# A change to a kernel

A Trainium2 kernel in Tile for eight cores. Each change is traced through the code before it is run; then its result is given, and at the end why.

## The inputs

From the reference program:

~~~python
kernel_name = 'mk_pixart_seq_d1_seqx_r2_af0890'
~~~

The reference program's inputs, by name, type and shape, before any split over the cores:

~~~text
x: bfloat16 [16, 100, 512]
cond_1024: bfloat16 [16, 512]
ctx_1024: bfloat16 [16, 722, 512]
L0_xcond_W_mod: bfloat16 [512, 3072]
L0_xcond_b_mod: bfloat16 [3072]
L0_xcond_W_qkv: bfloat16 [512, 1536]
L0_xcond_b_qkv: bfloat16 [1536]
L0_xcond_W_proj: bfloat16 [512, 512]
L0_xcond_b_proj: bfloat16 [512]
L0_xcond_W_qc: bfloat16 [512, 512]
L0_xcond_b_qc: bfloat16 [512]
L0_xcond_W_kvc: bfloat16 [512, 1024]
L0_xcond_b_kvc: bfloat16 [1024]
L0_xcond_W_cproj: bfloat16 [512, 512]
L0_xcond_b_cproj: bfloat16 [512]
L0_xcond_W_mlp1: bfloat16 [512, 2048]
L0_xcond_b_mlp1: bfloat16 [2048]
L0_xcond_W_mlp2: bfloat16 [2048, 512]
L0_xcond_b_mlp2: bfloat16 [512]
~~~

## The kernel

This version passes the check below.

~~~python
from contextlib import ExitStack
import concourse.bass as bass
import concourse.tile as tile
from concourse import mybir
from concourse.masks import make_identity
BF = mybir.dt.bfloat16
F32 = mybir.dt.float32
AF = mybir.ActivationFunctionType
ALU = mybir.AluOpType
P = "L0_xcond_"
NB = 2
T = 100
S = 722
H = 512
C = 4
SCALE = 32.0 ** -0.5
KT = 122
NKT = 6
KROWS = [122, 122, 122, 122, 122, 112]
EPS = 1e-6
I32 = mybir.dt.int32
RSQRT_MAGIC = 0x5F3759DF
SUM_MAX = 2.0 ** 40
SYNC = mybir.DependencyInfo(mybir.DependencyClass.Sync, mybir.DependencyReason.DATA)
def input_shard_spec():
    m = ("core_a", "core_b", "hbm")
    return {
        "x": (m, None, None),
        P + "W_mod": (None, m),
        P + "b_mod": (m,),
        "ctx_1024": (m, None, None),
    }
ACT_T = [[True, True, True], [False, True, False]]
ACT_K = [[False, True] * 4, [False] * 8]
ACT_V = [[False] * 6, [False] * 6]
ORDER = """
cols1 x_T1 cols1 x_stat1 x_T1 x_T0 x_stat0 x_T0 ctx_T00 x_stat1 centre0 ctx_T00 x_stat0 ctx_stat00 x_rstd
centre0 ctx_stat00 mod1_4 fold0 ctx_T02 ctx_stat05 x_rstd x_apply0 centre0 ctx_T02 ctx_T04 centre0 centre0
centre0 x_mod0 x_apply1 ctx_T04 x_mod0 x_mod1 x_mod1 k001 ctx_stat05 ctx_stat04 ctx_stat03 k001 k010
ctx_stat04 ctx_stat03 ctx_stat02 ctx_stat02 mod1_16 ctx_stat01 self_q1 k010 ctx_stat01 ctx_rstd0 self_q1
self_q0 ctx_rstd0 ctx_rstd0 self_k0 self_q0 self_k0 self_v0 self_v0 self_scores0 self_scores0 cols2 fold0
cols2 self_scores0 fold0 self_v1 fold1 x2_base0 ctx_stat11 x_base0 x_base0 ctx_stat11 self_attn0 x_base1
self_v1 x_base1 self_attn0 self_k1 ctx_stat14 self_attn0 self_k1 k000 ctx_stat14 ctx_stat15 x2_base1
self_attn0 self_attn0 self_scores1 self_scores1 centre1 k000 ctx_stat15 self_scores1 ctx_stat13 k020
ctx_stat12 centre1 k020 centre1 self_attn1 k030 self_attn1 ctx_stat13 ctx_stat12 ctx_stat10 centre1 self_proj0
self_attn1 k030 k011 self_attn1 self_attn1 centre1 self_proj0 self_proj1 k011 self_proj0 ln20 centre1
ctx_stat10 ctx_rstd1 ctx_rstd1 ln20 self_proj1 ctx_rstd1 ln20 ln20 ln20 v00 ln20 ln20 ln20 ln20 k021 v00
cross_q0 k021 self_proj1 ln21 cross_q0 k031 cs00 k031 cs00 v01 cs00 v02 v01 cs03 ctx_T10 v02 cs03 cs03 v03
ctx_T10 ln21 v03 cs01 ln21 cs01 ln21 ln21 pv00 ctx_T12 ln21 cs01 v05 ctx_T12 pv01 v05 cs04 ln21 cs04 ctx_T14
v04 cs04 ctx_T14 k101 ln21 v04 k101 cs05 cs05 k100 ln21 cross_q1 cs05 k100 cross_q1 k110 cs02 k130 k110 cs02
cs02 k130 k120 k121 k120 cs11 k111 k121 cs11 cs11 v10 k111 cs10 v10 cs10 k131 cs10 v14 k131 cs15 v14 cs15 v12
cs15 v12 v11 cs13 pv02 v11 cs13 pv03 cs13 pv04 pv05 cross_norm0 cs12 cross_norm0 fold1 fold1 v13 cross_norm0
cross_norm0 x1_base0 cs12 cross_out0 cs12 v13 x1_base1 cross_out0 pv10 cs14 cs14 ln30 v15 cs14 ln30 v15 ln30
pv11 pv12 ln30 pv13 ln30 ln30 ln30 pv14 x2_base0 ln30 pv15 ln30 ln30 ln30 cross_norm1 ln30 ln30 mlp1_01
cross_norm1 cross_norm1 cross_norm1 cross_out1 mlp1_01 mlp1_01 mlp1_01 mlp1_01 cross_out1 ln31 mlp1_00 ln31
mlp1_00 ln31 ln31 mlp1_00 mlp1_00 mlp1_00 mlp1_02 mlp1_02 mlp1_02 ln31 mlp1_02 ln31 mlp1_02 ln31 mlp1_03 ln31
x2_base1 ln31 ln31 ln31 mlp1_10 mlp1_03 mlp1_03 mlp1_03 mlp1_03 mlp1_10 mlp1_11 mlp1_10 mlp1_10 mlp1_10 flag
flag flag OPEN GUARD mlp2_00 mlp1_11 mlp1_11 mlp1_11 mlp1_13 mlp1_11 mlp2_00 mlp1_12 mlp1_13 mlp1_13 mlp2_00
mlp1_13 mlp1_13 mlp1_12 mlp2_00 mlp1_12 mlp1_12 mlp1_12 mlp2_00 mlp2_10 mlp2_00 mlp2_10 mlp2_10 mlp2_10
mlp2_00 mlp2_10 mlp2_10 send10 mlp2_11 mlp2_00 mlp2_00 mlp2_00 send00 mlp2_11 mlp2_11 mlp2_11 mlp2_11 mlp2_11
send11
""".split()
class InOrder:
    def __init__(self, tc, eng):
        self._tc, self._eng = tc, eng
    def __getattr__(self, name):
        f = getattr(self._eng, name)
        def call(*a, **k):
            return self._tc.keep_in_program_order(f(*a, **k))
        return call
def kernel(tc, ins, outs):
    nc = tc.nc
    out = outs[0]
    with ExitStack() as st:
        W = st.enter_context(tc.tile_pool(name="w", bufs=1))
        sb = st.enter_context(tc.tile_pool(name="sb", bufs=2))
        ps_s = st.enter_context(tc.tile_pool(name="ps_s", bufs=2, space=bass.MemoryType.PSUM))
        ps_x = st.enter_context(tc.tile_pool(name="ps_x", bufs=2, space=bass.MemoryType.PSUM))
        ps_a = st.enter_context(tc.tile_pool(name="ps_a", bufs=1, space=bass.MemoryType.PSUM))
        body(nc, tc, ins, out, W, sb, ps_s, ps_x, ps_a)
def body(nc, tc, ins, out, W, sb, ps_s, ps_x, ps_a):
    PE, ACT, DVE, POOL, q = (InOrder(tc, e) for e in (nc.tensor, nc.scalar, nc.vector, nc.gpsimd, nc.sync))
    def wt(shape, name, dt=BF, tag=None):
        return W.tile(shape, dt, name=name, tag=tag or name)
    def st(shape, name, dt=BF, tag=None, bufs=None):
        kw = {"bufs": bufs} if bufs else {}
        return sb.tile(shape, dt, name=name, tag=tag or name, **kw)
    def xps(shape, name, dt=F32):
        return ps_x.tile(shape, dt, name=name, tag="x")
    def sps(shape, name, dt=F32):
        return ps_s.tile(shape, dt, name=name, tag="s")
    nc.scalar.preload_act_table_set("natural_log_exp_and_others")
    x_nat = wt([T, NB, H], "x_nat")
    w_mod = wt([128, C, 3 * 128], "w_mod")
    w_qkv = wt([128, C, 3 * H], "w_qkv")
    w_proj = wt([128, C, H], "w_proj")
    w_qc = wt([128, C, H], "w_qc")
    w_kvc = [wt([128, C, H], "w_kc"), wt([128, C, H], "w_vc")]
    w_cproj = wt([128, C, H], "w_cproj")
    w_1 = wt([128, C, 4 * H], "w_1")
    w_2 = wt([128, 4 * C, H], "w_2")
    ctx_nat = [wt([KT, NKT, H], f"ctx_nat{b}") for b in range(NB)]
    ident = wt([128, 128], "ident")
    rows = [wt([67, 128], "rows0"), wt([12, 128], "rows1"), wt([36, 128], "rows2")]
    rmap = {}
    fill = [0, 0, 0]
    def wsrc(n):
        return ins[P + n].rearrange("(k p) n -> p k n", p=128)
    def row_loads(i, eng, names):
        for n in names:
            src = ins["cond_1024"].rearrange("b (k d) -> (b k) d", d=128) if n == "c" else \
                ins[P + n].rearrange("(k d) -> k d", d=128)
            if n == "b_kvc":
                src = src[C:2 * C, :]
            k = src.shape[0]
            r = fill[i]
            eng.dma_start(out=rows[i][r:r + k, :], in_=src)
            rmap[n] = (i, r)
            fill[i] += k
    def ctx_load(b, part):
        src, dst = ins["ctx_1024"][b], ctx_nat[b]
        if part == 0:
            q.dma_start(out=dst[:, 0:2, :], in_=src[0:2 * KT, :].rearrange("(t p) d -> p t d", p=KT))
        else:
            q.dma_start(out=dst[:, 2:5, :], in_=src[2 * KT:5 * KT, :].rearrange("(t p) d -> p t d", p=KT))
            q.dma_start(out=dst[0:KROWS[5], 5, :], in_=src[5 * KT:S, :])
    make_identity(nc, ident[:])
    row_loads(0, q, ("c",))
    row_loads(0, ACT, ("b_mod",))
    row_loads(1, ACT, ("b_qkv",))
    q.dma_start(out=w_mod[:], in_=wsrc("W_mod"))
    ctx_load(0, 0)
    q.dma_start(out=x_nat[:], in_=ins["x"].rearrange("b t d -> t b d"))
    q.dma_start(out=w_kvc[0][:], in_=wsrc("W_kvc")[:, :, 0:H])
    ctx_load(0, 1)
    def late_loads(after):
        g = q.dma_start(out=w_qkv[:, :, 0:2 * H], in_=wsrc("W_qkv")[:, :, 0:2 * H])
        tc.add_manual_dep(g.ins, after.ins.name, SYNC, reason="exchange first")
        q.dma_start(out=w_qkv[:, :, 2 * H:3 * H], in_=wsrc("W_qkv")[:, :, 2 * H:3 * H])
        q.dma_start(out=w_proj[:], in_=wsrc("W_proj"))
        row_loads(2, q, ("b_proj", "b_qc", "b_cproj", "b_mlp1", "b_mlp2", "b_kvc"))
        q.dma_start(out=w_qc[:], in_=wsrc("W_qc"))
        q.dma_start(out=w_kvc[1][:], in_=wsrc("W_kvc")[:, :, H:2 * H])
        ctx_load(1, 0)
        ctx_load(1, 1)
        q.dma_start(out=w_cproj[:], in_=wsrc("W_cproj"))
        q.dma_start(out=w_1[:], in_=wsrc("W_mlp1"))
        q.dma_start(out=w_2[:], in_=wsrc("W_mlp2"))
    ones32 = wt([128, 32], "ones32")
    DVE.memset(ones32[:], 1.0)
    onesH = wt([128, 128], "onesH")
    DVE.memset(onesH[:], 1.0 / H)
    eps_t = wt([128, 1], "eps_t", F32)
    DVE.memset(eps_t[:], EPS)
    warm = wt([128, H], "warm")
    DVE.memset(warm[:], 0.0)
    def ps_a_tile(name, tag):
        return ps_a.tile([128, 512], F32, name=name, tag=tag)
    def pe_warm(n):
        ps = ps_a_tile("warm_ps", "acc")
        for _ in range(n):
            PE.matmul(ps[:], lhsT=onesH[:], rhs=warm[:], start=True, stop=True)
    colt = [None] * 3
    def to_cols(i):
        n = rows[i].shape[0]
        cp = xps([128, n], f"cols_ps{i}", BF)
        PE.transpose(cp[:], rows[i][:], ident[0:n, 0:n])
        colt[i] = wt([128, n], f"cols{i}", F32)
        DVE.tensor_copy(out=colt[i][:], in_=cp[:])
    def col(n, k=0, cnt=1):
        i, r = rmap[n]
        return colt[i][:, r + k:r + k + cnt]
    def bcast(v, n=T):
        return v.unsqueeze(2).to_broadcast([128, v.shape[1], n])
    def mm4(ps, w, c0, rhs):
        for k in range(C):
            PE.matmul(ps, lhsT=w[:, k, c0:c0 + 128], rhs=rhs(k), start=(k == 0), stop=(k == C - 1))
    def proj_one(w, c0, rhs, name):
        ps = xps([128, C, T], name)
        for m in range(C):
            mm4(ps[:, m, :], w, c0 + m * 128, lambda k: rhs[:, k, :])
        return ps
    def layernorm_T(dst, xb, name, newton=False):
        sq = st([128, C, T], name + "sq", tag="lnsq")
        DVE.tensor_tensor(out=sq[:], in0=xb, in1=xb, op=ALU.mult)
        yield
        ps = xps([128, 2, T], name + "ps")
        for i, s_ in enumerate((xb, sq)):
            for k in range(C):
                PE.matmul(ps[:, i, :], lhsT=onesH[:], rhs=s_[:, k, :], start=(k == 0), stop=(k == C - 1))
        yield
        msq = st([128, T], name + "msq", F32, tag="lnmsq")
        ACT.activation(out=msq[:], in_=ps[:, 0, :], func=AF.Square)
        yield
        m = st([128, T], name + "m", tag="lnm")
        DVE.tensor_copy(out=m[:], in_=ps[:, 0, :])
        yield
        rs = st([128, T], name + "rs", tag="lnrs")
        if newton:
            DVE.scalar_tensor_tensor(out=msq[:], in0=ps[:, 1, :], scalar=EPS, in1=msq[:], op0=ALU.add, op1=ALU.subtract)
            y = st([128, T], name + "y", F32, tag="nwy")
            t = st([128, T], name + "t", F32, tag="nwt")
            DVE.tensor_scalar(out=t[:].bitcast(I32), in0=msq[:].bitcast(I32), scalar1=1, scalar2=None,
                              op0=ALU.arith_shift_right)
            DVE.tensor_scalar(out=y[:].bitcast(I32), in0=t[:].bitcast(I32), scalar1=-1.0, scalar2=float(RSQRT_MAGIC),
                              op0=ALU.mult, op1=ALU.add)
            for i in range(2):
                DVE.tensor_tensor(out=t[:], in0=y[:], in1=y[:], op=ALU.mult)
                DVE.scalar_tensor_tensor(out=t[:], in0=t[:], scalar=-0.5, in1=msq[:], op0=ALU.mult, op1=ALU.mult)
                DVE.scalar_tensor_tensor(out=(rs if i else y)[:], in0=t[:], scalar=1.5, in1=y[:], op0=ALU.add,
                                         op1=ALU.mult)
            yield
        else:
            DVE.tensor_tensor(out=msq[:], in0=ps[:, 1, :], in1=msq[:], op=ALU.subtract)
            yield
            ACT.activation(out=msq[:], in_=msq[:], func=AF.Ln, bias=eps_t[:])
            yield
            ACT.activation(out=rs[:], in_=msq[:], func=AF.Exp, scale=-0.5)
            yield
        DVE.tensor_tensor(out=dst, in0=xb, in1=m[:].unsqueeze(1).to_broadcast([128, C, T]), op=ALU.subtract)
        yield
        DVE.tensor_tensor(out=dst, in0=dst, in1=rs[:].unsqueeze(1).to_broadcast([128, C, T]), op=ALU.mult)
    def score_mm(dst, q_, k, k0, rows_, g, j):
        PE.matmul(dst, lhsT=k[32 * j:32 * j + 32, g, k0:k0 + rows_], rhs=q_[32 * j:32 * j + 32, g],
                  start=True, stop=True)
    def sum_mm(sm, p, rows_, first, last):
        for j in range(4):
            PE.matmul(sm[32 * j:32 * j + 32, 0:C * T], lhsT=ones32[0:rows_, :], rhs=p[0:rows_, j, :],
                      start=first, stop=last, skip_group_check=True, tile_position=(0, 32 * j))
    def pv_mm(acc, p, v, rows_, first, last):
        for g in range(C):
            for j in range(4):
                h = 4 * g + j
                PE.matmul(acc[32 * j:32 * j + 32, g * T:(g + 1) * T],
                          lhsT=v[0:rows_, h * 32:(h + 1) * 32], rhs=p[0:rows_, j, g * T:(g + 1) * T],
                          start=(first and g == 0), stop=last, skip_group_check=True,
                          tile_position=(0, 32 * j))
    def pv_norm(acc, sm, dst, name, n):
        rc = st([128, C * T], name + "rc", F32, tag="rc")
        ACT.activation(out=rc[:], in_=sm[:, 0:C * T], func=AF.Ln)
        yield
        ACT.activation(out=rc[:], in_=rc[:], func=AF.Exp, scale=-1.0)
        yield
        DVE.tensor_tensor(out=dst, in0=acc[:, 0:C * T].rearrange("p (c t) -> p c t", c=C),
                          in1=rc[:].rearrange("p (c t) -> p c t", c=C), op=ALU.mult)
        yield
        j = st([128, C * T], name + "j", tag="junk")
        DVE.scalar_tensor_tensor(out=j[:], in0=sm[:, 0:C * T], scalar=1.0, in1=rc[:], op0=ALU.mult, op1=ALU.add,
                                 accum_out=chk[:, n:n + 1])
    pe_warm(6)
    to_cols(0)
    sil = wt([128, 64], "sil", F32)
    ACT.activation(out=sil[:], in_=col("c", 0, 64), func=AF.Exp, scale=-1.0)
    DVE.tensor_scalar(out=sil[:], in0=sil[:], scalar1=1.0, scalar2=None, op0=ALU.add)
    DVE.reciprocal(out=sil[:], in_=sil[:])
    silb = wt([128, 16, C], "silb")
    DVE.tensor_tensor(out=silb[:].rearrange("p b k -> p (b k)"), in0=sil[:], in1=col("c", 0, 64), op=ALU.mult)
    pe_warm(4)
    mod_ps = xps([128, 3, 16], "mod_ps")
    for m in range(3):
        for k in range(C):
            PE.matmul(mod_ps[:, m, :], lhsT=w_mod[:, k, m * 128:(m + 1) * 128], rhs=silb[:, :, k],
                      start=(k == 0), stop=(k == C - 1))
    mod_s = wt([128, 8, 3, NB], "mod_s", F32)
    for m in range(3):
        mod_done = DVE.tensor_scalar(
            out=mod_s[:, :, m, :], in0=mod_ps[:, m, :].rearrange("p (s b) -> p s b", b=NB),
            scalar1=col("b_mod", m), scalar2=None, op0=ALU.add)
    late_loads(mod_done)
    modT = wt([128, 24, NB], "modT", F32)
    mod_v = modT[:].rearrange("p (r m) b -> p r (m b)", r=8)
    with tc.collective(replica_groups=[list(range(8))], shared_outs=[mod_v], sems=1) as cc:
        (recv,) = cc.sems
        inc = cc.remote_dma_broadcast_einops(mod_v, mod_s[:].rearrange("p s m b -> p s (m b)"), remote_sem=recv,
                                             rearrange="R p S f -> S p R f")
        cc.wait_inc(recv, inc, acquire=[mod_v])
    def per_b(shape, name, dt=BF, tag=None):
        return [wt(shape, f"{name}{b}", dt, f"{tag}{b}" if tag else None) for b in range(NB)]
    xn = per_b([T, H], "xn")
    xm = per_b([128, C, T], "xm")
    qT = per_b([128, C, T], "qT")
    kT = per_b([128, C, T], "kT")
    vS = per_b([T, H], "vS")
    pS = per_b([T, 4, C * T], "pS")
    xT = per_b([128, C, T], "xT")
    xbase = per_b([128, C, T], "xbase")
    x1 = per_b([128, C, T], "x1_")
    xq = per_b([128, C, T], "xq")
    qcT = per_b([128, C, T], "qcT")
    ctxT = per_b([128, C, S], "ctxT")
    KcT = per_b([128, C, S], "KcT")
    Vc = per_b([KT, NKT, H], "Vc")
    x2 = per_b([128, C, T], "x2_")
    x2g = per_b([128, C, T], "x2g_")
    chk = wt([128, 2 * NB], "chk", F32)
    okj = wt([128, 2 * NB], "okj")
    okn = wt([128, 1], "okn")
    flag = wt([1, 1], "flag", I32)
    xm2 = per_b([128, C, T], "xm2_")
    hT = per_b([128, 16, T], "hT", tag="ctx_nat")
    rsC = per_b([128, NKT], "rsC", F32)
    rsS = per_b([128, NKT], "rsS", F32)
    mvC = per_b([128, NKT, 2], "mvC", F32)
    mvX = wt([128, NB, 2], "mvX", F32)
    rsX = wt([128, NB], "rsX", F32)
    oS, oC, xl = per_b([128, C, T], "oS"), per_b([128, C, T], "oC"), per_b([128, C, T], "xl")
    bias_p = [wt([128, C], "bias_p0", F32), wt([128, C], "bias_p1", F32)]
    x3 = per_b([128, C, T], "x3_")
    PIECES = [1, 2]
    on = [[wt([T, H // PIECES[b]], f"on{b}{i}") for i in range(PIECES[b])] for b in range(NB)]
    accs, acss = [None] * NB, [None] * NB
    pC = [[None] * NKT for _ in range(NB)]
    POOL.memset(mvC[0][:], 1.0)
    POOL.memset(mvC[1][:], 1.0)
    def to_cols_u(i):
        n = rows[i].shape[0]
        cp = xps([128, n], f"cols_ps{i}", BF)
        PE.transpose(cp[:], rows[i][:], ident[0:n, 0:n])
        yield
        DVE.tensor_copy(out=colt[i][:], in_=cp[:])
    def row_stats(mv, src):
        bs = st([128, 6], "bs", F32, bufs=6)
        DVE.bn_stats(out=bs[0:src.shape[0], :], in_=src)
        yield
        DVE.bn_aggr(out=mv[0:src.shape[0], :], in_=bs[0:src.shape[0], :])
    def x_stat(b):
        return row_stats(mvX[:, b, :], x_nat[:, b, :])
    def x_rstd():
        ACT.activation(out=rsX[0:T, :], in_=mvX[0:T, :, 1], func=AF.Ln, bias=eps_t[0:T, :])
        yield
        ACT.activation(out=rsX[0:T, :], in_=rsX[0:T, :], func=AF.Exp, scale=-0.5)
    def x_apply(b):
        DVE.tensor_scalar(out=xn[b][:], in0=x_nat[:, b, :], scalar1=mvX[0:T, b, 0:1], scalar2=rsX[0:T, b:b + 1],
                          op0=ALU.subtract, op1=ALU.mult)
        yield
    def mod_one(s0):
        DVE.tensor_scalar(out=modT[:, s0:s0 + 4, :], in0=modT[:, s0:s0 + 4, :], scalar1=1.0,
                          scalar2=None, op0=ALU.add)
        yield
    def transposed(src, name):
        xp = xps([128, C, T], name, BF)
        for k in range(C):
            PE.transpose(xp[:, k, :], src[:, k * 128:(k + 1) * 128], ident[0:T, 0:T])
        return xp
    def x_T(b):
        xp = transposed(x_nat[:, b, :], f"x_ps{b}")
        yield
        ACT.copy(out=xT[b][:], in_=xp[:])
    def x_mod(b):
        xp = transposed(xn[b], f"xn_ps{b}")
        yield
        for k in range(C):
            if b == 0:
                DVE.tensor_scalar(out=xm[b][:, k, :], in0=xp[:, k, :], scalar1=modT[:, 4 + k, b:b + 1],
                                  scalar2=modT[:, k, b:b + 1], op0=ALU.mult, op1=ALU.add)
            else:
                ACT.activation(out=xm[b][:, k, :], in_=xp[:, k, :], func=AF.Identity,
                               scale=modT[:, 4 + k, b:b + 1], bias=modT[:, k, b:b + 1])
    def self_q(b):
        ps = proj_one(w_qkv, 0, xm[b], f"q_ps{b}")
        yield
        DVE.tensor_tensor(out=qT[b][:], in0=ps[:], in1=bcast(col("b_qkv", 0, 4)), op=ALU.add)
    def self_k(b):
        ps = proj_one(w_qkv, H, xm[b], f"k_ps{b}")
        yield
        ACT.copy(out=kT[b][:], in_=ps[:])
    def self_v(b):
        ps = xps([128, H], f"v_ps{b}")
        for k in range(C):
            PE.matmul(ps[0:T, :], lhsT=xm[b][:, k, :], rhs=w_qkv[:, k, 2 * H:3 * H],
                      start=(k == 0), stop=(k == C - 1))
        yield
        DVE.tensor_copy(out=vS[b][:], in_=ps[0:T, :])
    def scores(dst, name, q_, k_, k0, r, scale):
        pss = [sps([128, 2, 512], f"{name}_{pr}") for pr in range(2)]
        for g in range(C):
            for j in range(4):
                score_mm(pss[j // 2][0:r, j % 2, g * T:(g + 1) * T], q_, k_, k0, r, g, j)
        for pr in range(2):
            yield
            ACT.activation(out=dst[0:r, 2 * pr:2 * pr + 2, :], in_=pss[pr][0:r, :, 0:C * T], func=AF.Exp, scale=scale)
    def self_scores(b):
        return scores(pS[b], f"ss{b}", qT[b], kT[b], 0, T, SCALE)
    def acc_pair(name):
        return (ps_a_tile(f"acc_{name}", "acc"), ps_a_tile(f"sm_{name}", "sm"))
    def self_attn(b):
        acc, sm = acc_pair(f"s{b}")
        sum_mm(sm, pS[b], T, True, True)
        pv_mm(acc, pS[b], vS[b], T, True, True)
        yield
        yield from pv_norm(acc, sm, oS[b][:], f"so{b}", b)
    def fold_bias(i, w, bv, bo):
        r = st([128, C], f"bvr{i}", tag="bvr")
        DVE.tensor_copy(out=r[:], in_=bv())
        yield
        ps = xps([128, C], f"bf_ps{i}")
        for m in range(C):
            mm4(ps[:, m:m + 1], w, m * 128, lambda k: r[:, k:k + 1])
        yield
        DVE.tensor_tensor(out=bias_p[i][:], in0=ps[:], in1=bo(), op=ALU.add)
    def x_base(b):
        gb = st([128, C], f"gb{b}", F32, tag="gb")
        POOL.tensor_tensor(out=gb[:], in0=modT[:, 8:12, b], in1=bias_p[0][:], op=ALU.mult)
        yield
        POOL.tensor_tensor(out=xbase[b][:], in0=xT[b][:], in1=bcast(gb[:]), op=ALU.add)
    def self_proj(b):
        ps = proj_one(w_proj, 0, oS[b], f"pr_ps{b}")
        yield
        g = st([128, C, T], f"xg{b}", tag="xg")
        DVE.tensor_tensor(out=g[:], in0=ps[:], in1=bcast(modT[:, 8:12, b]), op=ALU.mult)
        yield
        DVE.tensor_tensor(out=xq[b][:], in0=g[:], in1=xbase[b][:], op=ALU.add)
    def x1_base(b):
        POOL.tensor_tensor(out=x1[b][:], in0=xq[b][:], in1=bcast(bias_p[1][:]), op=ALU.add)
        yield
    def ln2(b):
        return layernorm_T(xl[b][:], xq[b][:], f"ln2_{b}")
    def cross_q(b):
        ps = proj_one(w_qc, 0, xl[b], f"qc_ps{b}")
        yield
        DVE.tensor_tensor(out=qcT[b][:], in0=ps[:], in1=bcast(col("b_qc", 0, 4)), op=ALU.add)
    def centre(i, engs):
        ps = xps([128, H], f"wm_ps{i}")
        for k in range(C):
            PE.matmul(ps[:], lhsT=onesH[:], rhs=w_kvc[i][:, k, :], start=(k == 0), stop=(k == C - 1))
        yield
        wm = st([128, H], f"wm{i}", tag="wm")
        ACT.copy(out=wm[:], in_=ps[:])
        for k, eng in enumerate(engs):
            yield
            eng.tensor_tensor(out=w_kvc[i][:, k, :], in0=w_kvc[i][:, k, :], in1=wm[:], op=ALU.subtract)
    def ctx_T(b, t2, act=True):
        n = KROWS[t2] + KROWS[t2 + 1]
        ps = xps([128, C, 2 * KT], f"cxT{b}{t2}", BF)
        for t in (t2, t2 + 1):
            r, o = KROWS[t], (t - t2) * KT
            for k in range(C):
                PE.transpose(ps[:, k, o:o + r], ctx_nat[b][0:r, t, k * 128:(k + 1) * 128], ident[0:r, 0:r])
        yield
        dst = ctxT[b][:, :, t2 * KT:t2 * KT + n]
        if act:
            ACT.copy(out=dst, in_=ps[:, :, 0:n])
        else:
            DVE.tensor_copy(out=dst, in_=ps[:, :, 0:n])
    def ctx_stat(b, t):
        return row_stats(mvC[b][:, t, :], ctx_nat[b][0:KROWS[t], t, :])
    def ctx_rstd(b):
        ACT.activation(out=rsC[b][0:KT, :], in_=mvC[b][0:KT, :, 1], func=AF.Ln, bias=eps_t[0:KT, :])
        yield
        ACT.activation(out=rsC[b][0:KT, :], in_=rsC[b][0:KT, :], func=AF.Exp, scale=-0.5)
        yield
        POOL.tensor_scalar(out=rsS[b][0:KT, :], in0=rsC[b][0:KT, :], scalar1=SCALE, scalar2=None, op0=ALU.mult)
    def k_proj(b, m, hf, act):
        ps = xps([128, 361], f"kc{b}{m}{hf}")
        mm4(ps[:], w_kvc[0], m * 128, lambda k: ctxT[b][:, k, hf * 361:(hf + 1) * 361])
        yield
        dst = KcT[b][:, m, hf * 361:(hf + 1) * 361]
        if act:
            ACT.copy(out=dst, in_=ps[:])
        else:
            DVE.tensor_copy(out=dst, in_=ps[:])
    def v_proj(b, t, act):
        r = KROWS[t]
        ps = xps([128, 512], f"vc{b}{t}")
        for k in range(C):
            PE.matmul(ps[0:r, :], lhsT=ctxT[b][:, k, t * KT:t * KT + r], rhs=w_kvc[1][:, k, :],
                      start=(k == 0), stop=(k == C - 1))
        yield
        if act:
            ACT.activation(out=Vc[b][0:r, t, :], in_=ps[0:r, :], func=AF.Copy, scale=rsC[b][0:r, t:t + 1])
        else:
            DVE.tensor_scalar(out=Vc[b][0:r, t, :], in0=ps[0:r, :], scalar1=rsC[b][0:r, t:t + 1], scalar2=None,
                              op0=ALU.mult)
    def cross_scores(b, t):
        pC[b][t] = st([KT, 4, C * T], f"pc{b}{t}", tag="p_cross", bufs=9)
        r = KROWS[t]
        yield from scores(pC[b][t], f"cs{b}{t}", qcT[b], KcT[b], t * KT, r, rsS[b][0:r, t:t + 1])
    def cross_pv(b, t):
        if t == 0:
            accs[b] = acc_pair(f"c{b}")
        acc, sm = accs[b]
        sum_mm(sm, pC[b][t], KROWS[t], t == 0, t == NKT - 1)
        pv_mm(acc, pC[b][t], Vc[b][:, t], KROWS[t], t == 0, t == NKT - 1)
        yield
    def flag_up():
        DVE.tensor_scalar(out=okj[:], in0=chk[:], scalar1=SUM_MAX, scalar2=None, op0=ALU.is_le, op1=ALU.add,
                          accum_out=okn[:])
        yield
        ps = xps([1, 1], "ok_ps")
        PE.matmul(ps[:], lhsT=okn[:], rhs=ones32[:, 0:1], start=True, stop=True)
        yield
        DVE.tensor_scalar(out=flag[:], in0=ps[:], scalar1=128.0 * 2 * NB - 0.5, scalar2=None, op0=ALU.is_lt)
    def cross_norm(b):
        yield from pv_norm(*accs[b], oC[b][:], f"co{b}", NB + b)
    def cross_out(b):
        ps = proj_one(w_cproj, 0, oC[b], f"cp_ps{b}")
        yield
        DVE.tensor_tensor(out=x2[b][:], in0=ps[:], in1=x1[b][:], op=ALU.add)
    def ln3(b):
        yield from layernorm_T(xm2[b][:], x2[b][:], f"ln3_{b}", newton=b == 1)
        for k in range(C):
            yield
            DVE.tensor_scalar(out=xm2[b][:, k, :], in0=xm2[b][:, k, :], scalar1=modT[:, 16 + k, b:b + 1],
                              scalar2=modT[:, 12 + k, b:b + 1], op0=ALU.mult, op1=ALU.add)
    def x2_base(b):
        gm = st([128, C], f"gbm{b}", F32, tag="gbm")
        POOL.tensor_tensor(out=gm[:], in0=modT[:, 20:24, b], in1=col("b_mlp2", 0, 4), op=ALU.mult)
        yield
        POOL.tensor_tensor(out=x2g[b][:], in0=x2[b][:], in1=bcast(gm[:]), op=ALU.add)
    def mlp1(b, i):
        ps = xps([128, C, T], f"m1_{b}{i}")
        for m in range(C):
            mm4(ps[:, m, :], w_1, (i * C + m) * 128, lambda k: xm2[b][:, k, :])
        for m in range(C):
            yield
            c = i * C + m
            ACT.activation(out=hT[b][:, c, :], in_=ps[:, m, :], func=AF.Gelu_apprx_tanh, bias=col("b_mlp1", c))
    def mlp2(b, i):
        n = C // PIECES[b]
        ps = xps([128, n, T], f"m2_{b}{i}")
        for m in range(n):
            if m:
                yield
            for k in range(16):
                PE.matmul(ps[:, m, :], lhsT=w_2[:, k, (i * n + m) * 128:(i * n + m + 1) * 128],
                          rhs=hT[b][:, k, :], start=(k == 0), stop=(k == 15))
        for m in range(n):
            yield
            c = i * n + m
            DVE.scalar_tensor_tensor(out=x3[b][:, c, :], in0=ps[:, m, :], scalar=modT[:, 20 + c, b:b + 1],
                                     in1=x2g[b][:, c, :], op0=ALU.mult, op1=ALU.add)
        yield
        o_ps = sps([128, n * 128], f"o_ps{b}{i}", BF)
        for m in range(n):
            PE.transpose(o_ps[0:T, m * 128:(m + 1) * 128], x3[b][:, i * n + m, :], ident[:])
        yield
        DVE.tensor_copy(out=on[b][i][:], in_=o_ps[0:T, :])
    F = {}
    def key_scale(b):
        row, hi, lo = F["rs_row"], F["rs_hi"], F["rs_lo"]
        for t in range(NKT):
            r = KROWS[t]
            src = rsC[b][0:r, t:t + 1].to_broadcast([r, T])
            DVE.tensor_copy(out=hi[0:r, :], in_=src)
            DVE.tensor_tensor(out=lo[0:r, :], in0=src, in1=hi[0:r, :], op=ALU.subtract)
            ps = xps([128, KT], "rs_ps")
            for i, part in enumerate((hi, lo)):
                PE.matmul(ps[0:T, 0:r], lhsT=part[0:r, :], rhs=ident[0:r, 0:r], start=(i == 0), stop=(i == 1))
            DVE.tensor_copy(out=row[:, t * KT:t * KT + r], in_=ps[0:T, 0:r])
        return row
    def safe_attn(dst, q_, k_, vs, rows_, row):
        n = sum(rows_)
        halves = [(0, n)] if n <= 512 else [(0, n // 2), (n // 2, n // 2)]
        for g in range(C):
            acc = ps_a_tile("safe_acc", "acc")
            for j in range(4):
                s_ps = sps([128, 2, 512], "safe_s")
                s_sb, p, pb = (F[k][:, 0:n] for k in ("s", "p", "pb"))
                pt, m, z = F["pt"], F["m"], F["z"]
                for i, (o, w) in enumerate(halves):
                    PE.matmul(s_ps[0:T, i, 0:w], lhsT=q_[32 * j:32 * j + 32, g, :],
                              rhs=k_[32 * j:32 * j + 32, g, o:o + w], start=True, stop=True)
                    if row is None:
                        DVE.tensor_copy(out=s_sb[:, o:o + w], in_=s_ps[0:T, i, 0:w])
                    else:
                        DVE.tensor_tensor(out=s_sb[:, o:o + w], in0=s_ps[0:T, i, 0:w], in1=row[:, o:o + w], op=ALU.mult)
                DVE.tensor_reduce(out=m[:], in_=s_sb, axis=mybir.AxisListType.X, op=ALU.max)
                DVE.tensor_scalar(out=m[:], in0=m[:], scalar1=-SCALE, scalar2=None, op0=ALU.mult)
                ACT.activation(out=p, in_=s_sb, func=AF.Exp, scale=SCALE, bias=m[:])
                DVE.tensor_reduce(out=z[:], in_=p, axis=mybir.AxisListType.X, op=ALU.add)
                DVE.reciprocal(out=z[:], in_=z[:])
                DVE.tensor_scalar(out=pb, in0=p, scalar1=z[:], scalar2=None, op0=ALU.mult)
                pt_ps = xps([128, len(rows_), T], "safe_pt_ps", BF)
                o = 0
                for t, r in enumerate(rows_):
                    PE.transpose(pt_ps[0:r, t, :], pb[:, o:o + r], ident[0:T, 0:T])
                    DVE.tensor_copy(out=pt[0:r, t, :], in_=pt_ps[0:r, t, :])
                    o += r
                h = 4 * g + j
                for t, r in enumerate(rows_):
                    PE.matmul(acc[32 * j:32 * j + 32, 0:T], lhsT=vs(t)[0:r, h * 32:(h + 1) * 32], rhs=pt[0:r, t, :],
                              start=(t == 0), stop=(t == len(rows_) - 1), skip_group_check=True,
                              tile_position=(0, 32 * j))
            DVE.tensor_copy(out=dst[:, g, :], in_=acc[:, 0:T])
    def redo(b):
        def run(gen):
            for _ in gen:
                pass
        safe_attn(oS[b], qT[b], kT[b], lambda t: vS[b], [T], None)
        for f in (self_proj, x1_base, ln2, cross_q):
            run(f(b))
        safe_attn(oC[b], qcT[b], KcT[b], lambda t: Vc[b][:, t], KROWS, key_scale(b))
        run(cross_out(b))
        for f in (ln3, x2_base):
            if f"{f.__name__}{b}" in begun:
                run(f(b))
        for i in range(4):
            if f"mlp1_{b}{i}" in begun:
                run(mlp1(b, i))
    def guard():
        for n in begun:
            for _ in U[n]:
                pass
        E = mybir.EngineType
        for k, shape, dt, tag in (("rs_row", [T, S], F32, "w_vc"), ("rs_hi", [KT, T], BF, "xn0"),
                                  ("rs_lo", [KT, T], BF, "xn1"), ("s", [T, S], F32, "w_kc"), ("p", [T, S], F32, "w_qkv"),
                                  ("pb", [T, S], BF, "pS0"), ("pt", [KT, NKT, T], BF, "pS1"),
                                  ("m", [T, 1], F32, None), ("z", [T, 1], F32, None)):
            F[k] = wt(shape, "safe_" + k, dt, tag)
        bad = nc.values_load(flag[:], engines=[E.Activation, E.DVE, E.PE, E.Pool], min_val=0, max_val=1)
        with tc.If(bad > 0):
            for b in range(NB):
                redo(b)
    ov = out.rearrange("(r b) t d -> b t r d", b=NB)
    sends = [(b, i) for b in range(NB) for i in range(PIECES[b])]
    every = [wt([T, 8, H // PIECES[b]], f"every{b}{i}", tag=("ctxT0", "ctxT1", "w_mod")[n])
             for n, (b, i) in enumerate(sends)]
    def send(b, i):
        n, w = sends.index((b, i)), H // PIECES[b]
        e, sem = every[n], cc.sems[n]
        inc = cc.remote_dma_broadcast_einops(e[:], on[b][i][:], remote_sem=sem, repeat="R p f -> S p R f")
        cc.wait_inc(sem, inc, acquire=[e[:]])
        nc.sync.dma_start(out=ov[b][:, :, i * w:(i + 1) * w], in_=e[:])
        yield
    U = {}
    def unit(name, gen):
        U[name] = gen
    for i in (1, 2):
        colt[i] = wt([128, rows[i].shape[0]], f"cols{i}", F32)
        unit(f"cols{i}", to_cols_u(i))
    unit("x_rstd", x_rstd())
    for s0 in (4, 16):
        unit(f"mod1_{s0}", mod_one(s0))
    unit("fold0", fold_bias(0, w_proj, lambda: col("b_qkv", 8, 4), lambda: col("b_proj", 0, 4)))
    unit("fold1", fold_bias(1, w_cproj, lambda: col("b_kvc", 0, 4), lambda: col("b_cproj", 0, 4)))
    unit("centre0", centre(0, (DVE, DVE, POOL, POOL)))
    unit("centre1", centre(1, (POOL, POOL, POOL, POOL)))
    for b in range(NB):
        for f in (x_stat, x_apply, x_T, x_mod, self_q, self_k, self_v, self_scores, self_attn, x_base, self_proj,
                  x1_base, ln2, cross_q, ctx_rstd, cross_norm, cross_out, ln3, x2_base):
            unit(f"{f.__name__}{b}", f(b))
        for t in range(NKT):
            unit(f"ctx_stat{b}{t}", ctx_stat(b, t))
            unit(f"v{b}{t}", v_proj(b, t, ACT_V[b][t]))
            unit(f"cs{b}{t}", cross_scores(b, t))
            unit(f"pv{b}{t}", cross_pv(b, t))
        for t in range(0, NKT, 2):
            unit(f"ctx_T{b}{t}", ctx_T(b, t, ACT_T[b][t // 2]))
        for m in range(C):
            for hf in range(2):
                unit(f"k{b}{m}{hf}", k_proj(b, m, hf, ACT_K[b][2 * m + hf]))
            unit(f"mlp1_{b}{m}", mlp1(b, m))
        for i in range(PIECES[b]):
            unit(f"mlp2_{b}{i}", mlp2(b, i))
            unit(f"send{b}{i}", send(b, i))
    unit("flag", flag_up())
    begun = {}
    def step(n):
        if n == "warm":
            return pe_warm(1)
        if n == "GUARD":
            return guard()
        begun[n] = True
        next(U[n], None)
    with ExitStack() as stack:
        for n in ORDER:
            if n == "OPEN":
                cc = stack.enter_context(tc.collective(replica_groups=[list(range(8))], shared_outs=[e[:] for e in every],
                                                       sems=len(sends)))
            else:
                step(n)
~~~

## The check

Each version is built for the chip and then run in the instruction-level simulator with its race detector on. The run must end, and the outputs must be finite and agree with the reference within bounds. A version can fail by a data race, a semaphore race, a deadlock, NaN or inf, wrong values, a read of memory that it has not written, or a refusal by the build. The simulator fills memory that was never written with NaN and refuses most reads of bytes that still belong to an earlier tile. Tile gives a tile its slot at its first write; tiles of one tag take their slots in the order in which the code first writes them, while other ready work may be reordered; a deadlock over slots is found when the kernel is built.

## Change 1, to the kernel above

~~~diff
--- before.py
+++ after.py
@@ -34,31 +34,30 @@
 ACT_K = [[False, True] * 4, [False] * 8]
 ACT_V = [[False] * 6, [False] * 6]
 ORDER = """
-cols1 x_T1 cols1 x_stat1 x_T1 x_T0 x_stat0 x_T0 ctx_T00 x_stat1 centre0 ctx_T00 x_stat0 ctx_stat00 x_rstd
-centre0 ctx_stat00 mod1_4 fold0 ctx_T02 ctx_stat05 x_rstd x_apply0 centre0 ctx_T02 ctx_T04 centre0 centre0
-centre0 x_mod0 x_apply1 ctx_T04 x_mod0 x_mod1 x_mod1 k001 ctx_stat05 ctx_stat04 ctx_stat03 k001 k010
-ctx_stat04 ctx_stat03 ctx_stat02 ctx_stat02 mod1_16 ctx_stat01 self_q1 k010 ctx_stat01 ctx_rstd0 self_q1
-self_q0 ctx_rstd0 ctx_rstd0 self_k0 self_q0 self_k0 self_v0 self_v0 self_scores0 self_scores0 cols2 fold0
-cols2 self_scores0 fold0 self_v1 fold1 x2_base0 ctx_stat11 x_base0 x_base0 ctx_stat11 self_attn0 x_base1
-self_v1 x_base1 self_attn0 self_k1 ctx_stat14 self_attn0 self_k1 k000 ctx_stat14 ctx_stat15 x2_base1
-self_attn0 self_attn0 self_scores1 self_scores1 centre1 k000 ctx_stat15 self_scores1 ctx_stat13 k020
-ctx_stat12 centre1 k020 centre1 self_attn1 k030 self_attn1 ctx_stat13 ctx_stat12 ctx_stat10 centre1 self_proj0
-self_attn1 k030 k011 self_attn1 self_attn1 centre1 self_proj0 self_proj1 k011 self_proj0 ln20 centre1
-ctx_stat10 ctx_rstd1 ctx_rstd1 ln20 self_proj1 ctx_rstd1 ln20 ln20 ln20 v00 ln20 ln20 ln20 ln20 k021 v00
-cross_q0 k021 self_proj1 ln21 cross_q0 k031 cs00 k031 cs00 v01 cs00 v02 v01 cs03 ctx_T10 v02 cs03 cs03 v03
-ctx_T10 ln21 v03 cs01 ln21 cs01 ln21 ln21 pv00 ctx_T12 ln21 cs01 v05 ctx_T12 pv01 v05 cs04 ln21 cs04 ctx_T14
-v04 cs04 ctx_T14 k101 ln21 v04 k101 cs05 cs05 k100 ln21 cross_q1 cs05 k100 cross_q1 k110 cs02 k130 k110 cs02
-cs02 k130 k120 k121 k120 cs11 k111 k121 cs11 cs11 v10 k111 cs10 v10 cs10 k131 cs10 v14 k131 cs15 v14 cs15 v12
-cs15 v12 v11 cs13 pv02 v11 cs13 pv03 cs13 pv04 pv05 cross_norm0 cs12 cross_norm0 fold1 fold1 v13 cross_norm0
-cross_norm0 x1_base0 cs12 cross_out0 cs12 v13 x1_base1 cross_out0 pv10 cs14 cs14 ln30 v15 cs14 ln30 v15 ln30
-pv11 pv12 ln30 pv13 ln30 ln30 ln30 pv14 x2_base0 ln30 pv15 ln30 ln30 ln30 cross_norm1 ln30 ln30 mlp1_01
-cross_norm1 cross_norm1 cross_norm1 cross_out1 mlp1_01 mlp1_01 mlp1_01 mlp1_01 cross_out1 ln31 mlp1_00 ln31
-mlp1_00 ln31 ln31 mlp1_00 mlp1_00 mlp1_00 mlp1_02 mlp1_02 mlp1_02 ln31 mlp1_02 ln31 mlp1_02 ln31 mlp1_03 ln31
-x2_base1 ln31 ln31 ln31 mlp1_10 mlp1_03 mlp1_03 mlp1_03 mlp1_03 mlp1_10 mlp1_11 mlp1_10 mlp1_10 mlp1_10 flag
-flag flag OPEN GUARD mlp2_00 mlp1_11 mlp1_11 mlp1_11 mlp1_13 mlp1_11 mlp2_00 mlp1_12 mlp1_13 mlp1_13 mlp2_00
-mlp1_13 mlp1_13 mlp1_12 mlp2_00 mlp1_12 mlp1_12 mlp1_12 mlp2_00 mlp2_10 mlp2_00 mlp2_10 mlp2_10 mlp2_10
-mlp2_00 mlp2_10 mlp2_10 send10 mlp2_11 mlp2_00 mlp2_00 mlp2_00 send00 mlp2_11 mlp2_11 mlp2_11 mlp2_11 mlp2_11
-send11
+x_T0 ctx_T00 x_T0 x_stat1 ctx_T00 x_T1 x_stat1 x_stat0 x_T1 cols1 x_stat0 cols1 fold0 ctx_stat01 centre0
+x_rstd x_rstd x_apply1 ctx_T02 mod1_4 ctx_stat01 ctx_stat05 centre0 ctx_T02 ctx_stat05 ctx_T04 centre0 mod1_16
+x_apply0 ctx_stat04 ctx_T04 x_mod0 centre0 centre0 x_mod0 x_mod1 x_mod1 centre0 ctx_stat04 k021 ctx_stat00
+ctx_stat00 k031 ctx_stat02 k021 ctx_stat02 self_q1 ctx_stat03 k031 ctx_stat03 ctx_rstd0 self_q0 ctx_rstd0
+self_q1 ctx_rstd0 self_k0 self_q0 self_v0 self_k0 self_v1 self_v0 k011 self_v1 ctx_stat10 k011 self_scores0
+ctx_T10 ctx_stat11 self_scores0 centre1 ctx_T10 self_scores0 ctx_stat14 cols2 centre1 self_attn0 cols2
+ctx_stat11 ctx_stat10 x2_base1 ctx_stat14 centre1 ctx_stat12 fold0 k001 self_attn0 fold0 self_attn0 ctx_stat12
+ctx_stat13 k020 x_base0 k001 centre1 self_attn0 self_k1 k020 x_base0 self_attn0 self_proj0 self_k1 ctx_stat13
+fold1 ctx_stat15 centre1 ctx_T12 self_proj0 ctx_T12 self_scores1 self_proj0 centre1 k030 ln20 ctx_stat15
+ctx_rstd1 ln20 ctx_rstd1 k030 self_scores1 ctx_rstd1 x_base1 ln20 x_base1 ln20 ln20 v02 self_scores1 ln20
+x2_base0 ln20 v05 ln20 v02 ln20 v00 v05 cross_q0 v00 cross_q0 self_attn1 k000 self_attn1 self_attn1 ctx_T14
+k000 cs04 ctx_T14 cs04 k010 self_attn1 v10 cs04 self_attn1 k010 v10 cs00 cs00 v12 cs00 self_proj1 v12
+self_proj1 cs01 cs01 k131 self_proj1 ln21 k121 k131 cs01 ln21 k121 ln21 ln21 cs02 ln21 k101 cs02 ln21 v11 k101
+ln21 ln21 cs02 ln21 k110 v11 k110 cs05 v04 cs05 cs05 cross_q1 v04 cross_q1 cs03 k111 cs03 v14 k111 cs03 k130
+v14 cs13 k130 cs13 k100 v01 cs13 k100 k120 v01 cs14 k120 cs14 v13 cs14 v03 v13 fold1 cs12 fold1 v03 x1_base0
+cs12 pv00 pv01 x1_base1 cs12 pv02 pv03 pv04 pv05 cs10 cross_norm0 v15 cross_norm0 cs10 cross_norm0 cross_norm0
+cross_out0 cs10 v15 cross_out0 cs11 cs11 pv10 ln30 x2_base0 ln30 cs11 ln30 ln30 ln30 cs15 ln30 ln30 pv11 cs15
+pv12 pv13 cs15 pv14 ln30 pv15 ln30 ln30 ln30 cross_norm1 ln30 cross_norm1 ln30 mlp1_03 cross_norm1 cross_norm1
+mlp1_02 flag mlp1_03 mlp1_03 mlp1_03 mlp1_03 mlp1_02 mlp1_02 mlp1_01 mlp1_02 mlp1_02 cross_out1 mlp1_01
+mlp1_01 mlp1_01 mlp1_01 cross_out1 mlp1_00 ln31 x2_base1 ln31 mlp1_00 mlp1_00 ln31 ln31 mlp1_00 ln31 mlp1_00
+ln31 flag OPEN GUARD mlp2_00 mlp2_00 mlp2_00 flag ln31 ln31 ln31 mlp2_00 ln31 ln31 mlp2_00 mlp1_10 mlp2_00
+mlp2_00 mlp2_00 mlp1_10 mlp2_00 mlp1_10 mlp1_13 mlp1_10 mlp2_00 send00 mlp1_10 mlp1_13 mlp1_11 mlp1_13 mlp1_13
+mlp1_13 mlp1_11 mlp1_11 mlp1_12 mlp1_11 mlp1_11 mlp1_12 mlp1_12 mlp1_12 mlp1_12 mlp2_10 mlp2_10 mlp2_10
+mlp2_11 mlp2_10 mlp2_10 mlp2_11 mlp2_11 mlp2_10 send10 mlp2_11 mlp2_11 mlp2_11 send11
 """.split()
 class InOrder:
     def __init__(self, tc, eng):
~~~

### Trace

1. The diff has one hunk, and it replaces the whole `ORDER` string. No unit body, tile, tag or shape changes. What moves is the position of each generator step, so it touches these things:
   - the slot rings: PSUM tag "x" (2 slots), tag "s" (2 slots), tags "acc" and "sm" (1 each), `bs` (6), `p_cross` (9), and the two-slot SBUF tags;
   - the tags reused by later tiles (`ctx_nat0`, `ctx_nat1`, `w_vc`, `ctxT0` and others);
   - the place of `flag` around `OPEN` and `GUARD`;
   - the order of the three sends.

2. Front end: does any reader run ahead of its writer?
   - `x_T0 ctx_T00 x_T0 ... ctx_T00` closes both. `x_stat1` and `x_stat0` each get two steps before `x_rstd x_rstd`.
   - `x_apply1` and then `x_apply0` precede `x_mod0` and `x_mod1`, and `mod1_4` precedes both, so `modT[:, 4 + k, ...]` already holds the 1 + scale value.
   - `cols1` has both steps before `fold0` reads `col("b_qkv", 8, 4)`.

3. `centre0` takes six steps: matmul, copy to `wm`, then four subtractions. The list has it after ctx_stat01, after ctx_stat05, after ctx_T04, twice after x_mod0, and once after x_mod1, which makes six. The next projection is `k021`, so `w_kvc[0]` is fully centred. `k021` reads ctxT[0] columns 361 to 721. `ctx_T02` and `ctx_T04` have both steps done by then, so the columns from 244 to 721 are written.

4. `ctx_rstd0` reads mvC[0] for all six tiles. Pairs 01, 05, 04, 00, 02 and 03 are each closed before it. For b = 1, stats 10, 11 and 14 are open together, then 12, 13 and 15 follow, and `ctx_rstd1` comes after the second step of 15. At most three `bs` tiles are live against `bufs=6`, so no bn_stats waits on a later bn_aggr of the same engine.

5. Can the "x" ring lock? A third live tile could be fatal if the release came later on an in-order engine. The walk of opens and closes:
   - centre0+ctx_T02, then ctx_T04, x_mod0, x_mod1 singly.
   - k021+k031, k031+self_q1, self_q1+self_q0, self_q0+self_k0, self_k0+self_v0, self_v0+self_v1, self_v1+k011.
   - ctx_T10+centre1, centre1+cols2, fold0+k001, k001+k020, k020+self_k1, self_k1+self_proj0, self_proj0+ctx_T12, k030+ln20.
   - v02+v05, v05+v00, v00+cross_q0, k000+ctx_T14, k010+v10, v12+self_proj1, k131+k121, k121+ln21, k101+v11, v11+k110, v04+cross_q1, k111+v14, v14+k130, k100+v01, v01+k120, v13+v03, v03+fold1, v15+cross_out0.
   
   Never more than two are live, and each third open stands after a close in program order. The ring stays acyclic here.

6. Self-attention. `self_scores0` has its three steps and `self_v0` two before the first `self_attn0`. `self_k1` closes before `self_scores1`. `self_attn0` appears five times, and oS[0] is written at the fourth, before `self_proj0` starts. `self_attn1` also appears five times, before `self_proj1`. `x_base0` needs bias_p[0], written by fold0's third step in `k001 self_attn0 fold0`; the first `x_base0` comes later. `cols2` is complete before that step and before `x2_base1` reads `col("b_mlp2", 0, 4)`.

7. Norms. Plain `layernorm_T` takes nine steps. ln20 and ln21 are listed nine times each before `cross_q0` and `cross_q1`. `ln30` has 13 (nine, then four scalings, the last ending the generator) before `mlp1_03`. None of these closes short.

8. Cross scores: which halves of KcT are needed?
   - `cs04` reads keys 488 to 609, so it needs k001, k011, k021 and k031. All four are closed.
   - `cs00` needs the hf = 0 set, and k010's second step stands two entries before it.
   - `cs13` reads 366 to 487, needing k101, k111, k121 and k131: closed.
   - `cs12` reads 244 to 365 across both halves. k100, k120 and k130 closed earlier, as did k110.
   - cs10, cs11 and cs15 follow.
   
   In the "s" ring each cs finishes its three steps before the next begins.

9. `p_cross`: tiles are first written in order 04, 00, 01, 02, 05, 03, 13, 14, 12. That is exactly nine. The tenth, cs10, comes after `pv00 ... pv05`, which release six. Had cs10 preceded pv00, PE's own later matmul would have been the releaser; the list avoids that. Each pv runs in order 0 to 5, so `t == 0` supplies the start flag. The Trainium skill's PSUM page says the start matmul clears the bits of its whole bank on the quadrants it writes. The code's `first and g == 0` start is issued first per quadrant, and the PE queue keeps matmuls in program order, so the moved pv steps do not disturb it.

10. V tiles: centre1 has six steps before `v02`. v03 closes just before `pv00`; v15 closes before `pv15`. `cross_norm0` has four steps before `pv10` takes "acc" and "sm", and self_attn1 is finished before `pv00` takes them. Single-slot tags are handed over in order.

11. `flag` is the bold move. Step one stands after the fourth `cross_norm1`, which writes the last column of `chk`; the other three columns come from finished units. So okj reads no unwritten column. Step two is before `OPEN`. Step three is listed after `GUARD`: is `flag` read unwritten by `values_load`? No: guard starts with `for n in begun: for _ in U[n]: pass`, which issues the write first. The later `flag` and ln31 entries meet `next(U[n], None)` and do nothing.

12. At `GUARD`, ln31 has six of its eleven steps; guard drains the rest. In `redo(1)`, ln31 and x2_base1 are begun, so they rerun, while mlp1_1x are not begun and run afterwards on the current xm2[1]. All four mlp1_0x are begun. The branch is consistent.

13. Tag reuse. hT[0] takes `ctx_nat0` at the first Gelu write, after every ctx_nat[0] transpose and statistic; hT[1] is written only after GUARD. `w_vc`, `w_kc`, `w_qkv`, `xn` and `pS` have no listed ordinary user after GUARD. ctxT0 and ctxT1 have their last projections (v03, v15) before `OPEN`, so the receive tiles follow all the readers.

14. Tail. mlp2_00 takes ten steps, and the tenth stands right before `send00`. mlp1_10, 13, 11 and 12 have five each before `mlp2_10`. mlp2_10 has six before `send10` and mlp2_11 six before `send11`. The "x" ring holds mlp2_00+mlp1_10, then mlp2_00 closes at its eighth step before mlp1_13 opens. Sends now go 00, 10, 11. Each uses its own `cc.sems[n]` and its own `every` tile, and all cores run the same list, so no increment can meet another's wait.

15. Weighing: no fault has been found. The riskiest move is flag's third step listed after `GUARD`; the draining loop in `guard` closes it. The p_cross ring at its exact limit of nine comes next, closed by pv00 to pv05 ahead of cs10. What the collective builder does inside is not printed. The forecast is a pass.

Verdict before the run: it passes the check (chance of passing: 92 in 100).

### Result

The version passed the check.

## Why change 1 passed

A near version read memory that it had not written, or went out of bounds:

~~~text
concourse.bass_interp.WorkerFailure: Worker process crashed during simulation: 1 (exit code 1), 2 (exit code 1), 3 (exit code 1), 4 (exit code 1), 5 (exit code 1), 6 (exit code 1), 7 (exit code 1)
Worker 1 raised RuntimeError: Attempt to read data for sbuf tensor chk_241 (id: 63) accessed memory that's uninitialized
(The other workers' errors are in this exception's `raised`, and on stderr.)
~~~

From that version to this one:

~~~diff
--- before.py
+++ after.py
@@ -35,27 +35,27 @@
 ACT_V = [[False] * 6, [False] * 6]
 ORDER = """
-cols1 x_T1 x_T1 cols1 ctx_stat01 ctx_T00 x_stat1 x_T0 ctx_T00 ctx_stat01 fold0 x_stat1 x_stat0 x_T0 ctx_T02
-ctx_stat04 ctx_T04 ctx_stat02 ctx_T02 ctx_stat04 ctx_stat02 x_stat0 ctx_stat00 ctx_T04 centre0 ctx_stat03
-x_rstd x_rstd ctx_stat00 ctx_stat03 x_apply0 x_apply1 x_mod0 ctx_stat05 centre0 mod1_4 ctx_stat05 x_mod0
-centre0 x_mod1 ctx_rstd0 ctx_rstd0 x_mod1 centre0 self_q0 centre0 centre0 mod1_16 flag self_q0 self_k0
-ctx_rstd0 k011 self_k0 self_v0 k011 k021 self_v0 self_scores0 k021 fold0 self_scores0 cols2 cols2 fold0 fold1
-x2_base1 self_scores0 x_base1 self_q1 ctx_stat11 x_base0 x_base1 ctx_stat10 k000 x_base0 self_q1 ctx_stat13
-self_attn0 x2_base0 self_k1 k000 self_attn0 ctx_stat13 self_attn0 ctx_stat11 ctx_stat10 ctx_stat12 k020
-self_k1 self_attn0 centre1 k020 ctx_stat12 self_attn0 self_proj0 centre1 ctx_stat15 centre1 ctx_stat14
-self_scores1 self_v1 self_scores1 self_proj0 centre1 ctx_stat15 self_proj0 self_scores1 ctx_stat14 ln20 k031
-self_v1 ctx_rstd1 centre1 ctx_rstd1 k031 ln20 k030 ln20 ln20 centre1 ln20 ln20 ln20 self_attn1 k030 ln20 k010
-self_attn1 ln20 ctx_rstd1 self_attn1 cross_q0 k010 self_attn1 v00 cross_q0 self_attn1 self_proj1 v00 cs01
-self_proj1 v02 cs01 self_proj1 ln21 cs01 k001 v02 k001 cs00 ln21 cs00 v01 ln21 ln21 ln21 cs00 ln21 ctx_T10 v01
-ln21 cs02 ln21 ctx_T10 pv00 cs02 ln21 pv01 cs02 ctx_T12 v04 ctx_T12 cs03 v04 v05 cs03 cs03 ctx_T14 v05 pv02
-ctx_T14 cs05 cross_q1 cs05 v13 cs05 cross_q1 k120 v13 cs04 k120 k131 cs04 k100 cs04 k131 k111 k100 k121 k111
-k101 k121 v14 k101 k130 v14 cs13 k130 k110 cs13 v12 cs13 k110 v03 v12 fold1 cs10 v03 cs10 fold1 x1_base1 pv03
-cs10 pv04 x1_base0 pv05 cs11 cross_norm0 v11 cs11 cs11 flag v11 cross_norm0 flag cs14 cross_norm0 v15 cs14
-cross_norm0 cs14 cross_out0 v15 cs12 cross_out0 v10 cs12 ln30 x2_base0 cs12 ln30 v10 ln30 ln30 cs15 ln30 ln30
-pv10 ln30 cs15 pv11 pv12 cs15 pv13 pv14 ln30 pv15 ln30 ln30 cross_norm1 ln30 ln30 cross_norm1 ln30 cross_norm1
-mlp1_02 cross_norm1 mlp1_00 mlp1_02 mlp1_02 mlp1_02 mlp1_02 mlp1_00 mlp1_03 mlp1_00 mlp1_00 mlp1_00 cross_out1
-mlp1_03 mlp1_03 mlp1_03 mlp1_03 cross_out1 mlp1_01 ln31 x2_base1 ln31 mlp1_01 mlp1_01 ln31 ln31 ln31 mlp1_01
-mlp1_01 ln31 OPEN GUARD mlp2_00 mlp2_00 mlp2_00 mlp2_00 ln31 mlp2_00 ln31 ln31 ln31 ln31 mlp2_00 mlp2_00
-mlp1_10 mlp2_00 mlp2_00 mlp1_10 mlp1_13 mlp1_10 mlp2_00 send00 mlp1_10 mlp1_10 mlp1_13 mlp1_11 mlp1_13 mlp1_13
-mlp1_13 mlp1_11 mlp1_12 mlp1_11 mlp1_11 mlp1_11 mlp1_12 mlp1_12 mlp1_12 mlp1_12 mlp2_10 mlp2_10 mlp2_10
+x_T0 ctx_T00 x_T0 x_stat1 ctx_T00 x_T1 x_stat1 x_stat0 x_T1 cols1 x_stat0 cols1 fold0 ctx_stat01 centre0
+x_rstd x_rstd x_apply1 ctx_T02 mod1_4 ctx_stat01 ctx_stat05 centre0 ctx_T02 ctx_stat05 ctx_T04 centre0 mod1_16
+x_apply0 ctx_stat04 ctx_T04 x_mod0 centre0 centre0 x_mod0 x_mod1 x_mod1 centre0 ctx_stat04 k021 ctx_stat00
+ctx_stat00 k031 ctx_stat02 k021 ctx_stat02 self_q1 ctx_stat03 k031 ctx_stat03 ctx_rstd0 self_q0 ctx_rstd0
+self_q1 ctx_rstd0 self_k0 self_q0 self_v0 self_k0 self_v1 self_v0 k011 self_v1 ctx_stat10 k011 self_scores0
+ctx_T10 ctx_stat11 self_scores0 centre1 ctx_T10 self_scores0 ctx_stat14 cols2 centre1 self_attn0 cols2
+ctx_stat11 ctx_stat10 x2_base1 ctx_stat14 centre1 ctx_stat12 fold0 k001 self_attn0 fold0 self_attn0 ctx_stat12
+ctx_stat13 k020 x_base0 k001 centre1 self_attn0 self_k1 k020 x_base0 self_attn0 self_proj0 self_k1 ctx_stat13
+fold1 ctx_stat15 centre1 ctx_T12 self_proj0 ctx_T12 self_scores1 self_proj0 centre1 k030 ln20 ctx_stat15
+ctx_rstd1 ln20 ctx_rstd1 k030 self_scores1 ctx_rstd1 x_base1 ln20 x_base1 ln20 ln20 v02 self_scores1 ln20
+x2_base0 ln20 v05 ln20 v02 ln20 v00 v05 cross_q0 v00 cross_q0 self_attn1 k000 self_attn1 self_attn1 ctx_T14
+k000 cs04 ctx_T14 cs04 k010 self_attn1 v10 cs04 self_attn1 k010 v10 cs00 cs00 v12 cs00 self_proj1 v12
+self_proj1 cs01 cs01 k131 self_proj1 ln21 k121 k131 cs01 ln21 k121 ln21 ln21 cs02 ln21 k101 cs02 ln21 v11 k101
+ln21 ln21 cs02 ln21 k110 v11 k110 cs05 v04 cs05 cs05 cross_q1 v04 cross_q1 cs03 k111 cs03 v14 k111 cs03 k130
+v14 cs13 k130 cs13 k100 v01 cs13 k100 k120 v01 cs14 k120 cs14 v13 cs14 v03 v13 fold1 cs12 fold1 v03 x1_base0
+cs12 pv00 pv01 x1_base1 cs12 pv02 pv03 pv04 pv05 cs10 cross_norm0 v15 cross_norm0 cs10 cross_norm0 cross_norm0
+cross_out0 cs10 v15 cross_out0 cs11 cs11 pv10 ln30 x2_base0 ln30 cs11 ln30 ln30 ln30 cs15 ln30 ln30 pv11 cs15
+pv12 pv13 cs15 pv14 ln30 pv15 ln30 ln30 ln30 cross_norm1 ln30 cross_norm1 ln30 mlp1_03 cross_norm1 cross_norm1
+mlp1_02 flag mlp1_03 mlp1_03 mlp1_03 mlp1_03 mlp1_02 mlp1_02 mlp1_01 mlp1_02 mlp1_02 cross_out1 mlp1_01
+mlp1_01 mlp1_01 mlp1_01 cross_out1 mlp1_00 ln31 x2_base1 ln31 mlp1_00 mlp1_00 ln31 ln31 mlp1_00 ln31 mlp1_00
+ln31 flag OPEN GUARD mlp2_00 mlp2_00 mlp2_00 flag ln31 ln31 ln31 mlp2_00 ln31 ln31 mlp2_00 mlp1_10 mlp2_00
+mlp2_00 mlp2_00 mlp1_10 mlp2_00 mlp1_10 mlp1_13 mlp1_10 mlp2_00 send00 mlp1_10 mlp1_13 mlp1_11 mlp1_13 mlp1_13
+mlp1_13 mlp1_11 mlp1_11 mlp1_12 mlp1_11 mlp1_11 mlp1_12 mlp1_12 mlp1_12 mlp1_12 mlp2_10 mlp2_10 mlp2_10
 mlp2_11 mlp2_10 mlp2_10 mlp2_11 mlp2_11 mlp2_10 send10 mlp2_11 mlp2_11 mlp2_11 send11
 """.split()
~~~

The place where this order could most easily break is `flag`. Its first step issues the `DVE.tensor_scalar` that reads all of `chk`, shape [128, 2 * NB], so four columns. Those columns are written only by the last instruction of `pv_norm`, through `accum_out=chk[:, n:n + 1]`: the fifth steps of `self_attn0` and `self_attn1`, and the fourth steps of `cross_norm0` and `cross_norm1`.

The near version lists `mod1_16 flag self_q0`, ahead of every `self_attn` and `cross_norm` entry. No column had a writer yet, and the message says so: a read of `chk_241` "accessed memory that's uninitialized".

The passing order has `cross_norm1 cross_norm1 mlp1_02 flag`. By then `cross_norm1` has had four steps and the other three units are complete, so all four columns are written. The message and the generator code decide this: a unit issues its instructions at its turn in `ORDER`, and a reader listed before its only writers finds nothing to depend on.

The third `flag` entry stands after `GUARD`, yet `guard` first runs `for n in begun:` / `for _ in U[n]:`. That drains the unit and issues the write of `flag` before `nc.values_load(flag[:], ...)`.

On a chip. No chip run of this version is shown, and a pass in the simulator leaves that open.

The trace in hindsight. The forecast was right. Step 11 decided it: it puts the first `flag` step behind the fourth `cross_norm1`, and has the third issued by the draining loop, ahead of `values_load`. The near run broke exactly the first of these conditions. Step 15 ranked the third `flag` entry as riskiest, while the near run failed on the first; both were traced. Recounted and correct: six `centre0` steps, nine `p_cross` tiles before `pv00`, thirteen `ln30` steps, six of eleven `ln31` steps before `GUARD`, ten `mlp2_00` steps before `send00`. The pass settles, for the simulator, the slot rings and the new order of sends. Whether the `redo` branch ran is not shown, so step 12 rests on the code alone; the collective builder's inside was left out, as step 15 says.

To carry over. When an order list of generator steps is reshuffled, count for each moved reader the steps of every unit that writes its bytes, here all four `chk` columns before the first `flag`, and count any loop that drains begun units as issuing their remaining steps.
